# Moving the tile-4 product of the first three groups from GpSimd to the Vector engine, with the start-up order on the Scalar engine rearranged

A Trainium2 kernel in raw Bass, reviewed for correctness before it was run.

## The reference

~~~python
import numpy as np
import jax
import jax.numpy as jnp
def _softmax(x, axis=-1):
    return jax.nn.softmax(x, axis=axis)
def _gelu(x):
    return jax.nn.gelu(x, approximate=True)
def _silu(x):
    return jax.nn.silu(x)
def _sigmoid(x):
    return jax.nn.sigmoid(x)
def _layernorm(x, axis=-1, eps=1e-05):
    m = jnp.mean(x, axis=axis, keepdims=True)
    v = jnp.var(x, axis=axis, keepdims=True)
    return (x - m) / jnp.sqrt(v + eps)
def _scatter_add(tgt, idx, src, axis=0):
    return tgt.at[idx].add(src)
def _segment_sum(src, seg, n):
    return jax.ops.segment_sum(src, seg, n)
kernel_name = 'mk_rec_standalone_d1_rec_r8_120f6f'
def setup_inputs(seed: int=0):
    np.random.seed(seed)
    _w = jnp.asarray
    def _rec_inputs():
        import jax
        import jax.numpy as jnp
        _rk = jax.random.key(seed)
        r_x = -0.000611745 + 1.00059 * jax.random.normal(jax.random.fold_in(_rk, 1), (2048, 39, 16), jnp.float32)
        return r_x
    r_x = _rec_inputs()
    def _L0_rec_setup():
        import jax, jax.numpy as jnp
        import numpy as np
        key = jax.random.key(seed)
        k1, k2, k3 = jax.random.split(key, 3)
        B, M, D = (512, 39, 16)
        H = [128, 128]
        x = jax.random.normal(k1, (B, M, D), dtype=jnp.float32)
        W0 = jax.random.normal(k2, (1, M * M, H[0]), dtype=jnp.float32) * 0.05
        W1 = jax.random.normal(k3, (1, M * H[0], H[1]), dtype=jnp.float32) * 0.05
        return {'x': x, 'W0': W0, 'W1': W1}
    _L0_rec_all = _L0_rec_setup()
    _L0_rec_in = {k: v for k, v in _L0_rec_all.items() if k in ('W0', 'W1')}
    del _L0_rec_all
    return {'r_x': r_x, 'L0_rec_W0': _L0_rec_in['W0'], 'L0_rec_W1': _L0_rec_in['W1']}
def reference(r_x, L0_rec_W0, L0_rec_W1):
    import jax
    import jax.numpy as jnp
    def _L0_rec_ref(x, W0, W1):
        import jax, jax.numpy as jnp
        import numpy as np
        m = x.shape[1]
        x0 = x
        xk = x
        outs = []
        for W in (W0, W1):
            Hk = xk.shape[1]
            Hn = W.shape[-1]
            Wr = W.reshape(m, Hk, Hn)
            xk = jnp.einsum('bid,bjd,ijh->bhd', x0, xk, Wr)
            outs.append(xk)
        result = jnp.concatenate(outs, axis=1)
        return jnp.sum(result, axis=-1)
    y = _L0_rec_ref(r_x, L0_rec_W0, L0_rec_W1)
    return y
_drawn_inputs = setup_inputs
def setup_inputs(seed=0):
    import zlib
    import numpy as np
    out = dict(_drawn_inputs(seed))
    spreads = {}
    factors = {}
    for name, (base, spread) in spreads.items():
        noise = np.random.default_rng([zlib.crc32(name.encode()), seed]).standard_normal(out[name].shape)
        drawn = base * np.exp(spread * noise) if base else spread * noise
        out[name] = jnp.asarray(drawn.astype(out[name].dtype))
    for name, factor in factors.items():
        out[name] = (out[name] * factor).astype(out[name].dtype)
    return out
~~~

## The kernel before

This version passed the check below.

~~~python
from contextlib import ExitStack
import numpy as np
import concourse.bass as bass
from concourse import mybir
F32 = mybir.dt.float32
F32R = mybir.dt.float32r
ALU = mybir.AluOpType
COPY = mybir.ActivationFunctionType.Copy
SQUARE = mybir.ActivationFunctionType.Square
P = 128
B, M, D = 2048, 39, 16
H = 128
GC = 512
NG = B * D // GC
NT = 6
FULL = NT
TILES = NT + 1
HALF = M // 3
PLACE = {0: 0, 2: 1, 3: 2, 4: 3, 5: 4}
BOTH_RIGHT = 1
NR = len(PLACE)
PARTS = (slice(0, 2), slice(2, 4), slice(4, 5))
PART_OF = {0: 0, BOTH_RIGHT: 0, 2: 0, 3: 1, 4: 1, 5: 2}
STARS = (3, 4, 5)
LEFT = range(18, 30)
PICKED = range(14, 34)
SUB = 32
LO_ROW = 2 * SUB
NQ = GC // P
BQ = P // D
GB = GC // D
MI = M + 1
CB = 8
NB = CB * GC // D
NCH = NG // CB
IB = MI // CB
CP = CB // 2
DVE_PROD = (0, 2, 3, 5)
DVE_LOW = (0, 2, 3)
POOL_PROD = (1, 4)
POOL_LOW = (1, 4, 5)
PSUM_F = {0: 0, 2: 1, 3: 0}
BEFORE_IN_F = {0: (-1, 3), 2: (-1, 2), 3: (0, 0)}
SBUF_F = {5: 0, 1: 1, 4: 2}
ORDER = (*range(NT), FULL, FULL)
HIGH = (0, 1, 2, 4, 3, 5)
NU = len(PARTS)
W0_PART = 4
W0_FROM = {0: 1, W0_PART: 2, FULL: 3}
NW = 4
EARLY = 1
PIECES = -(-M // NW)
W1_SLOT = 6
WARM = 10
def rows_of(s, late):
    if s > CB:
        return range(0) if late else range(M - 1, M)
    cut = IB * (s - 1) + (EARLY if s > 1 else 0)
    return range(cut, min(IB * s, M - 1)) if late else range(IB * (s - 1), cut)
def piece(p):
    return slice(NW * p, min(NW * p + NW, M))
def pieces_before(row):
    return min(-(-row // NW), PIECES)
def triples():
    def point(x, i):
        return HALF * (i % 3) + x % HALF
    yield from ((point(x, 0), point(x, 1), point(x, 2)) for x in range(HALF))
    for x in range(HALF):
        for y in range(x + 1, HALF):
            for i in range(3):
                yield point(x, i), point(y, i), point((x + y) * (HALF + 1) // 2, i + 1)
def labels():
    system = list(triples())
    whole = {k * len(system) // P for k in range(P)}
    count = [0] * M
    rows = []
    for triple in (system[k] for k in sorted(whole)):
        apex = min(triple, key=lambda v: (count[v], v))
        count[apex] += 1
        rows.append((apex, *(v for v in triple if v != apex)))
    pairs = [(t[k], t[l]) for n, t in enumerate(system) if n not in whole
             for k, l in ((0, 1), (0, 2), (1, 2))]
    pairs += [(i, i) for i in range(M) if i not in LEFT]
    cap = [len(STARS) * c for c in count]
    held = {v: [] for v in range(M)}
    def settle(pair, tried):
        for v in pair:
            if v in tried:
                continue
            tried.add(v)
            if len(held[v]) < cap[v]:
                held[v].append(pair)
                return True
            for other in held[v]:
                if settle(other, tried):
                    held[v].remove(other)
                    held[v].append(pair)
                    return True
        return False
    for pair in pairs:
        assert settle(pair, set())
    out = []
    for apex, b, c in rows:
        out.append((apex, b, c, *(sum(held[apex].pop()) - apex for _ in STARS)))
    return np.array(out)
def pair_slots(of):
    for m, row in enumerate(of.tolist()):
        for t, k in PLACE.items():
            yield t, m, row[0], row[1 + k]
        yield BOTH_RIGHT, m, row[1 + PLACE[0]], row[1 + PLACE[2]]
def left_rows(u):
    n = len(PICKED)
    for k, i in enumerate(LEFT):
        yield SUB * u + PICKED.index(i), i, "high"
        yield SUB * u + n + k, i, "weight's low"
        yield LO_ROW + SUB * u + PICKED.index(i), i, "low"
def build(nc, xa, xb, xd, xpairs, w0a, w0b, w1, ident, out):
    with ExitStack() as ctx:
        def sb(name, shape, dt=F32):
            return ctx.enter_context(nc.sbuf_tensor(name, shape, dt))
        def ps(name, shape):
            return ctx.enter_context(nc.psum_tensor(name, shape, F32))
        def sem(name):
            return ctx.enter_context(nc.semaphore(name))
        w0h = sb("w0h", [P, NT, H], F32R)
        w0l = sb("w0l", [P, NT, H], F32R)
        w0q = sb("w0q", [P, 2, H], F32R)
        w1h = sb("w1h", [P, M, H], F32R)
        w1l = sb("w1l", [P, M, H], F32R)
        gh = sb("gh", [P, MI * NB], F32R)
        gl = sb("gl", [P, MI * NB], F32R)
        xs = sb("xs", [P, 2, GC])
        xr = sb("xr", [P, 2, NR, GC])
        xp = sb("xp", [P, GC])
        sq = sb("sq", [P, GC], F32R)
        fs = sb("fs", [P, len(SBUF_F), GC])
        fh = sb("fh", [P, NT, GC], F32R)
        fl = sb("fl", [P, NT, GC], F32R)
        x1 = sb("x1", [P, GC])
        x1th = sb("x1th", [P, NQ, H], F32R)
        x1tl = sb("x1tl", [P, NQ, H], F32R)
        xdr = sb("xdr", [P, 2, 2, NQ, MI])
        xdhl = sb("xdhl", [P, 2, 2, NQ, 2, MI], F32R)
        xbd = sb("xbd", [P, 2, BQ, NQ, 2, MI], F32R)
        w1r = sb("w1r", [P, NW, H])
        outs = sb("outs", [P, 2, NB])
        idn = sb("idn", [P, P])
        acc = ps("acc", [P, GC])
        fin = ps("fin", [P, GC])
        pg = ps("pg", [P, 2, GC])
        turn = ps("turn", [P, GC])
        xl = ps("xl", [P, GC])
        fp = ps("fp", [P, 2, GC])
        outs_as_w = outs[:, :, :].rearrange("p a b -> p (a b)").rearrange("p (t h) -> p t h", h=H)
        w0a_raw = [fs[:, SBUF_F[4], :].rearrange("p (t h) -> p t h", h=H),
                   w1r[:, :, :]]
        w0b_raw = [outs_as_w, x1[:, :].rearrange("p (t h) -> p t h", h=H)]
        ident_in = sem("ident_in")
        w0_sum = sem("w0_sum")
        w0_high = sem("w0_high")
        w0_ready = sem("w0_ready")
        xbd_zero = sem("xbd_zero")
        w1_in = sem("w1_in")
        w1_high = sem("w1_high")
        w1_ready = sem("w1_ready")
        w1_ready_dve = sem("w1_ready_dve")
        xs_in = [sem("xs_in0"), sem("xs_in1")]
        xr_in = [[sem(f"xr_in{u}{s}") for s in range(2)] for u in range(NU)]
        xp_in = sem("xp_in")
        xl_ready = sem("xl_ready")
        sq_high = sem("sq_high")
        sq_ready = sem("sq_ready")
        xd_in = [sem("xd_in0"), sem("xd_in1")]
        xd_high = sem("xd_high")
        xd_low = sem("xd_low")
        xbd_in = [sem("xbd_in0"), sem("xbd_in1")]
        prod_dve = sem("prod_dve")
        prod_pool = sem("prod_pool")
        high_done = sem("high_done")
        low_dve = sem("low_dve")
        low_pool = sem("low_pool")
        main_done = sem("main_done")
        x1_ready = sem("x1_ready")
        turned = sem("turned")
        x1t_high = sem("x1t_high")
        x1t_low = sem("x1t_low")
        g_done = sem("g_done")
        g_high = sem("g_high")
        g_low = sem("g_low")
        fin_done = sem("fin_done")
        out1_ready = sem("out1_ready")
        out2_ready = sem("out2_ready")
        outs_dma = sem("outs_dma")
        w0a_in = [sem("w0a_in0"), sem("w0a_in1")]
        w0b_in = [outs_dma, sem("w0b_in1")]
        def halves(p):
            a, b = piece(p).start, piece(p).stop
            cut = (a + b + 1) // 2
            return slice(a, cut), slice(cut, b)
        def w1_raw(p):
            return w1r[:, 0:piece(p).stop - piece(p).start, :]
        def tile_n(g, t):
            return TILES * g + t + 1
        def nth_of(tiles, g, t):
            return len(tiles) * g + tiles.index(t) + 1
        def nth(j, gi):
            return CB // 2 * j + gi // 2 + 1
        def f_at(t):
            return fp[:, PSUM_F[t], :] if t in PSUM_F else fs[:, SBUF_F[t], :]
        def wait_product(eng, g, t):
            if t in POOL_PROD:
                eng.wait_ge(prod_pool, nth_of(POOL_PROD, g, t))
            else:
                eng.wait_ge(prod_dve, nth_of(DVE_PROD, g, t))
        def wait_high(eng, g, t):
            eng.wait_ge(high_done, nth_of(HIGH, g, t))
        def wait_low(eng, g, t):
            if t in POOL_LOW:
                eng.wait_ge(low_pool, nth_of(POOL_LOW, g, t))
            else:
                eng.wait_ge(low_dve, nth_of(DVE_LOW, g, t))
        def g_at(g_buf, odd, gi, q):
            bs = slice(q * BQ, (q + 1) * BQ)
            if odd:
                return g_buf.rearrange("p (m i b) -> p m i b", m=CB, b=GB)[:, gi % CB, :, bs]
            return g_buf.rearrange("p (u m r b) -> p m u r b", u=CB, m=CB, b=GB)[:, gi % CB, :, :, bs]
        def g_row(g_buf, odd, i):
            if odd:
                return g_buf.rearrange("p (m i b) -> p i m b", m=CB, b=GB)[:, i, :, :]
            return g_buf.rearrange("p (u m r b) -> p u r m b", u=CB, m=CB, b=GB)[:, i // IB, i % IB, :, :]
        def x1t_at(g):
            if g == NG - 1:
                return [part[:, 0, :].rearrange("p (q h) -> p q h", h=H) for part in (fh, fl)]
            return x1th, x1tl
        def g_bank(g, q):
            if g == NG - 1:
                return (fp[:, 0, :], fp[:, 1, :], xl[:, :], acc[:, :])[q]
            return pg[:, q % 2, :]
        def g_psum(g, odd, q):
            rows = g_bank(g, q).rearrange("p (b i) -> p b i", b=BQ)[:, :, 0:MI]
            if odd:
                return rows.rearrange("p b i -> p i b")
            return rows.rearrange("p b (u r) -> p u r b", r=IB)
        block = ctx.enter_context(nc.Block())
        @block.sync
        def _(sp):
            def load_x(j, gi):
                sp.dma_start(xs[:, gi % 2, :], xa[CB * j + gi]).then_inc(xs_in[gi % 2], 16)
            def load_right(j, gi, u):
                sp.dma_start(xr[:, gi % 2, PARTS[u], :], xb[CB * j + gi][:, PARTS[u], :])\
                  .then_inc(xr_in[u][gi % 2], 16)
            def load_pair(pn):
                sp.dma_start(xp[:, :], xpairs[pn]).then_inc(xp_in, 16)
            def load_xd(g):
                sp.dma_start(xdr[:, g % 2, :, :, :], xd[g]).then_inc(xd_in[g % 2], 16)
            def w0a_load(k):
                sp.dma_start(w0a_raw[k], w0a[:, W0_PART * k:W0_PART * k + W0_PART, :]).then_inc(w0a_in[k], 16)
            def w0b_load(k):
                sp.dma_start(w0b_raw[k], w0b[:, W0_PART * k:W0_PART * k + W0_PART, :]).then_inc(w0b_in[k], 16)
            def w1_load(p):
                if p:
                    sp.wait_ge(w1_ready, p)
                    sp.wait_ge(w1_ready_dve, p)
                else:
                    sp.wait_ge(w0_ready, 3)
                sp.dma_start(w1_raw(p), w1[:, piece(p), :]).then_inc(w1_in, 16)
            def blocks(g, gi, first):
                if first and gi < 2:
                    sp.wait_ge(xbd_zero, 1)
                else:
                    sp.wait_ge(g_done, NQ * (g - 1))
                if first and gi == 0:
                    sp.wait_ge(main_done, 1)
                s = gi % 2
                for b in range(0, BQ, 2):
                    rows = slice(D * b, D * b + 2 * D)
                    sp.dma_start(xbd[rows, s, b:b + 2, :, :, :].rearrange("p b q s i -> p (b q s i)").bitcast(F32),
                                 xdhl[rows, s, :, :, :, :].rearrange("p b q s i -> p (b q s i)").bitcast(F32))\
                      .then_inc(xbd_in[s], 16)
            def send(c):
                sp.wait_ge(out1_ready, c + 1)
                sp.wait_ge(out2_ready, c + 1)
                sp.dma_start(out[c], outs[:, :, :]).then_inc(outs_dma, 16)
            def send_half(c, k):
                sp.wait_ge((out1_ready, out2_ready)[k], c + 1)
                sp.dma_start(out[c][:, k, :], outs[:, k, :]).then_inc(outs_dma, 16)
            def chunk(j, first, second, last):
                for gi in range(CB):
                    g = CB * j + gi
                    more2 = not (last and gi + 2 >= CB)
                    more3 = not (last and gi + 3 >= CB)
                    if more3:
                        wait_product(sp, g + 1, 4)
                        wait_product(sp, g + 1, 2)
                        load_x(j, gi + 3)
                        load_right(j, gi + 3, 0)
                    blocks(g, gi, first)
                    if gi % 2 == 0 and more2:
                        sp.wait_ge(sq_ready, CP * j + gi // 2 + 1)
                        load_pair(CP * j + gi // 2 + 1)
                    if more3:
                        wait_product(sp, g + 1, 3)
                        load_right(j, gi + 3, 1)
                    if more3:
                        wait_product(sp, g + 1, 5)
                        load_right(j, gi + 3, 2)
                    if not (last and gi + 1 >= CB):
                        sp.wait_ge(xd_low, g + 2)
                    if more3:
                        load_xd(g + 3)
                    if (first or second) and 0 <= g + 1 - W1_SLOT < PIECES:
                        w1_load(g + 1 - W1_SLOT)
                    if gi == 2 and not (first or second):
                        send(j - 2)
            load_x(0, 0)
            load_right(0, 0, 0)
            w0a_load(0)
            w0b_load(0)
            load_right(0, 0, 1)
            load_right(0, 0, 2)
            w0a_load(1)
            w0b_load(1)
            load_pair(0)
            load_x(0, 1)
            load_right(0, 1, 0)
            load_right(0, 1, 1)
            load_right(0, 1, 2)
            load_xd(0)
            sp.dma_start(idn[:, :], ident).then_inc(ident_in, 16)
            load_xd(1)
            wait_product(sp, 0, 4)
            wait_product(sp, 0, 2)
            load_x(0, 2)
            load_right(0, 2, 0)
            wait_product(sp, 0, 3)
            load_right(0, 2, 1)
            wait_product(sp, 0, 5)
            load_right(0, 2, 2)
            sp.wait_ge(xd_low, 1)
            load_xd(2)
            chunk(0, True, False, False)
            chunk(1, False, True, False)
            for j in range(2, NCH - 1):
                chunk(j, False, False, False)
            chunk(NCH - 1, False, False, True)
            send(NCH - 2)
            send_half(NCH - 1, 0)
            send_half(NCH - 1, 1)
            sp.wait_ge(outs_dma, 16 * (NCH + 2))
        @block.tensor
        def _(pe):
            def main(j, gi, t, fresh):
                g = CB * j + gi
                if t == 0 and not fresh:
                    pe.wait_ge(x1_ready, g)
                if fresh and t in W0_FROM:
                    pe.wait_ge(w0_ready, W0_FROM[t])
                if t == FULL:
                    if gi % 2 == 0:
                        pe.wait_ge(sq_ready, CP * j + gi // 2 + 1)
                    nc.tensor.matmul(acc[:, :], w0q[:, gi % 2, :], sq[:, :], start=False, stop=True)\
                      .then_inc(main_done, 1)
                    return
                wait_high(pe, g, t)
                wait_low(pe, g, t)
                nc.tensor.matmul(acc[:, :], w0h[:, t, :], fh[:, t, :], start=t == 0, stop=False)
                nc.tensor.matmul(acc[:, :], w0l[:, t, :], fh[:, t, :], start=False, stop=False)
                nc.tensor.matmul(acc[:, :], w0h[:, t, :], fl[:, t, :], start=False, stop=False)\
                  .then_inc(main_done, 1)
            def fill_turn(g, fresh):
                pe.wait_ge(x1_ready, g + 1)
                if fresh:
                    pe.wait_ge(ident_in, 16)
                else:
                    pe.wait_ge(x1t_low, g)
                for q in range(NQ):
                    last = nc.tensor.transpose(turn[:, q * H:(q + 1) * H], x1[:, q * P:(q + 1) * P], idn[:, :])
                last.then_inc(turned, 1)
            def warm_up():
                pe.wait_ge(xbd_zero, 1)
                zeros = xbd[:, 0, :, :, :, :].rearrange("p b q s i -> p (b q s i)")
                for _ in range(WARM):
                    nc.tensor.matmul(acc[:, :], zeros[:, 0:H], zeros[:, 0:GC], start=True, stop=True)
            def g_tile(j, gi, q, fresh):
                g = CB * j + gi
                s = gi % 2
                if q == 0:
                    pe.wait_ge(x1t_low, g + 1)
                    pe.wait_ge(xbd_in[s], 16 * (BQ // 2) * nth(j, gi))
                if g < NG - 1 and not (fresh and q < 2):
                    pe.wait_ge(g_low, NQ * g + q - 1)
                o = g_bank(g, q).rearrange("p (b i) -> p b i", b=BQ)[:, :, 0:MI]
                xh, xlo = xbd[:, s, :, q, 0, :], xbd[:, s, :, q, 1, :]
                th, tl = x1t_at(g)
                nc.tensor.matmul(o, th[:, q, :], xh, start=True, stop=False)
                nc.tensor.matmul(o, th[:, q, :], xlo, start=False, stop=False)
                nc.tensor.matmul(o, tl[:, q, :], xh, start=False, stop=True).then_inc(g_done, 1)
            def final(c, odd, rows, fresh):
                if not rows:
                    return
                if rows[0] == 0:
                    pe.wait_ge(g_low, CB * NQ * (c + 1))
                    if not fresh:
                        pe.wait_ge(out2_ready, c)
                if fresh:
                    pe.wait_ge(w1_ready, pieces_before(rows[-1] + 1))
                    pe.wait_ge(w1_ready_dve, pieces_before(rows[-1] + 1))
                o = fin[:, 0:NB]
                for i in rows:
                    h, lo = g_row(gh, odd, i), g_row(gl, odd, i)
                    nc.tensor.matmul(o, w1h[:, i, :], h, start=i == 0, stop=False)
                    nc.tensor.matmul(o, w1l[:, i, :], h, start=False, stop=False)
                    last = nc.tensor.matmul(o, w1h[:, i, :], lo, start=False, stop=i == M - 1)
                    if i == M - 1:
                        last.then_inc(fin_done, 1)
            def last_rows(j, gi, first, second, odd, late):
                if gi and not first:
                    final(j - 1, not odd, rows_of(gi, late), second)
                if not gi and not (first or second):
                    final(j - 2, odd, rows_of(CB, late), False)
            def last_row(j, gi, first, second, odd):
                if gi == 1 and not (first or second):
                    final(j - 2, odd, rows_of(CB + 1, False), False)
            def chunk(j, first, second, last, odd):
                for gi in range(CB):
                    g = CB * j + gi
                    fresh = first and gi == 0
                    last_row(j, gi, first, second, odd)
                    if not (first and gi < 2):
                        for q in (0, 1):
                            g_tile(j, gi - 2, q, first and gi == 2)
                    last_rows(j, gi, first, second, odd, False)
                    main(j, gi, 0, fresh)
                    main(j, gi, 1, fresh)
                    if not (first and gi < 2):
                        for q in (2, 3):
                            g_tile(j, gi - 2, q, False)
                    main(j, gi, 2, fresh)
                    if not fresh:
                        fill_turn(g - 1, first and gi == 1)
                    main(j, gi, 3, fresh)
                    main(j, gi, 4, fresh)
                    main(j, gi, 5, fresh)
                    last_rows(j, gi, first, second, odd, True)
                    main(j, gi, FULL, fresh)
            warm_up()
            chunk(0, True, False, False, False)
            chunk(1, False, True, False, True)
            for j in range(2, NCH - 1):
                chunk(j, False, False, False, j % 2 == 1)
            chunk(NCH - 1, False, False, True, True)
            for q in (0, 1):
                g_tile(NCH - 1, CB - 2, q, False)
            final(NCH - 2, False, range(IB * (CB - 1), M - 2), False)
            fill_turn(NG - 1, False)
            for q in (2, 3):
                g_tile(NCH - 1, CB - 2, q, False)
            final(NCH - 2, False, range(M - 2, M), False)
            for q in range(NQ):
                g_tile(NCH - 1, CB - 1, q, False)
            final(NCH - 1, True, range(M), False)
        @block.scalar
        def _(act):
            def high(g, t, fresh):
                if not fresh:
                    act.wait_ge(main_done, tile_n(g - 1, t))
                wait_product(act, g, t)
                nc.scalar.activation(fh[:, t, :], f_at(t), COPY).then_inc(high_done, 1)
            def left_out(j, gi, fresh):
                g = CB * j + gi
                act.wait_ge(xs_in[gi % 2], 16 * nth(j, gi))
                if not fresh:
                    act.wait_ge(prod_dve, len(DVE_PROD) * g)
                nc.scalar.activation(xl[:, :], xs[:, gi % 2, :], COPY).then_inc(xl_ready, 1)
            def squares(pn, fresh):
                act.wait_ge(xp_in, 16 * (pn + 1))
                if not fresh:
                    act.wait_ge(main_done, tile_n(2 * pn - 1, FULL))
                nc.scalar.activation(sq[:, :], xp[:, :], SQUARE).then_inc(sq_high, 1)
                act.wait_ge(sq_high, 2 * pn + 1)
                nc.scalar.activation(xp[LO_ROW:P, :], xp[LO_ROW:P, :], SQUARE).then_inc(sq_high, 1)
            def x1_out(g, fresh):
                act.wait_ge(main_done, tile_n(g, FULL))
                if fresh:
                    act.wait_ge(w0_ready, 3)
                else:
                    act.wait_ge(turned, g)
                nc.scalar.activation(x1[:, :], acc[:, :], COPY).then_inc(x1_ready, 1)
            def xd_split(j, gi, fresh):
                g = CB * j + gi
                act.wait_ge(xd_in[gi % 2], 16 * nth(j, gi))
                if not fresh:
                    act.wait_ge(xbd_in[gi % 2], 16 * (BQ // 2) * (nth(j, gi) - 1))
                nc.scalar.activation(xdhl[:, gi % 2, :, :, 0, :], xdr[:, gi % 2, :, :, :], COPY).then_inc(xd_high, 1)
            def turned_high(g):
                act.wait_ge(turned, g + 1)
                nc.scalar.activation(x1t_at(g)[0][:, :, :], turn[:, :].rearrange("p (q h) -> p q h", h=H), COPY)\
                  .then_inc(x1t_high, 1)
            def g_high_part(j, gi, q, odd, held):
                act.wait_ge(g_done, NQ * (CB * j + gi) + q + 1)
                if held is not None:
                    act.wait_ge(out1_ready, held)
                nc.scalar.activation(g_at(gh, odd, gi, q), g_psum(CB * j + gi, odd, q), COPY).then_inc(g_high, 1)
            def final_out(c):
                act.wait_ge(fin_done, c + 1)
                act.wait_ge(outs_dma, 16 * (c + 1))
                nc.scalar.activation(outs[:, 1, :], fin[:, 0:NB], COPY).then_inc(out2_ready, 1)
            def w1_high_part(p):
                act.wait_ge(w1_in, 16 * (p + 1))
                nc.scalar.activation(w1h[:, piece(p), :], w1_raw(p), COPY).then_inc(w1_high, 1)
            def chunk(j, first, second, last, odd):
                for gi in range(CB):
                    g = CB * j + gi
                    prev = not (first and gi == 0)
                    prev2 = not (first and gi < 2)
                    more = not (last and gi == CB - 1)
                    was_odd = odd if gi > 1 else not odd
                    if prev and not (first and gi == 1):
                        x1_out(g - 1, False)
                    if gi == 1 and not (first or second):
                        final_out(j - 2)
                    if prev2:
                        g_high_part(j, gi - 2, 0, was_odd, j - 1 if gi == 1 else None)
                        g_high_part(j, gi - 2, 1, was_odd, None)
                    if more:
                        high(g + 1, 0, False)
                    if first and gi == 0:
                        x1_out(0, True)
                    if gi % 2 == 0 and prev:
                        squares(CP * j + gi // 2, False)
                    if prev2:
                        g_high_part(j, gi - 2, 2, was_odd, None)
                    if more:
                        high(g + 1, 1, False)
                    if prev2:
                        g_high_part(j, gi - 2, 3, was_odd, None)
                    if more:
                        high(g + 1, 2, False)
                    if prev:
                        turned_high(g - 1)
                    if more:
                        xd_split(j, gi + 1, first and gi == 0)
                    if (first or second) and 0 <= g - W1_SLOT < PIECES:
                        w1_high_part(g - W1_SLOT)
                    if more:
                        high(g + 1, 4, False)
                        high(g + 1, 3, False)
                    if more:
                        high(g + 1, 5, False)
                    if not (last and gi + 2 >= CB):
                        left_out(j, gi + 2, False)
            left_out(0, 0, True)
            high(0, 0, True)
            act.wait_ge(w0_sum, 1)
            nc.scalar.activation(w0h[:, 0:W0_PART, :], w0a_raw[0], COPY).then_inc(w0_high, 1)
            high(0, 1, True)
            high(0, 2, True)
            high(0, 4, True)
            high(0, 3, True)
            act.wait_ge(w0_sum, 2)
            nc.scalar.activation(w0h[:, W0_PART:NT, :], w0a_raw[1][:, 0:NT - W0_PART, :], COPY).then_inc(w0_high, 1)
            nc.scalar.activation(x1th[:, 0:2, :], w0a_raw[1][:, NT - W0_PART:W0_PART, :], COPY).then_inc(w0_high, 1)
            nc.scalar.activation(w0q[:, :, :], w0b_raw[1][:, NT - W0_PART:W0_PART, :], COPY).then_inc(w0_high, 1)
            high(0, 5, True)
            squares(0, True)
            xd_split(0, 0, True)
            left_out(0, 1, False)
            chunk(0, True, False, False, False)
            chunk(1, False, True, False, True)
            for j in range(2, NCH - 1):
                chunk(j, False, False, False, j % 2 == 1)
            chunk(NCH - 1, False, False, True, True)
            x1_out(NG - 1, False)
            for q in (0, 1):
                g_high_part(NCH - 1, CB - 2, q, True, None)
            turned_high(NG - 1)
            for q in (2, 3):
                g_high_part(NCH - 1, CB - 2, q, True, None)
            final_out(NCH - 2)
            for q in range(NQ):
                g_high_part(NCH - 1, CB - 1, q, True, NCH - 1 if q == 0 else None)
            final_out(NCH - 1)
        @block.vector
        def _(dve):
            def product(j, gi, t, fresh):
                g = CB * j + gi
                if t == DVE_PROD[0]:
                    dve.wait_ge(xl_ready, g + 1)
                dve.wait_ge(xr_in[PART_OF[t]][gi % 2], 16 * nth(j, gi))
                dg, dt = BEFORE_IN_F.get(t, (-1, t))
                if not (fresh and dg < 0):
                    wait_low(dve, g + dg, dt)
                nc.vector.tensor_tensor(f_at(t), xl[:, :], xr[:, gi % 2, PLACE[t], :], ALU.mult).then_inc(prod_dve, 1)
            def low(g, t):
                wait_high(dve, g, t)
                nc.vector.tensor_tensor(fl[:, t, :], f_at(t), fh[:, t, :], ALU.subtract).then_inc(low_dve, 1)
            def squares_low(pn):
                dve.wait_ge(sq_high, 2 * pn + 2)
                nc.vector.tensor_tensor(sq[LO_ROW:P, :], xp[LO_ROW:P, :], sq[LO_ROW:P, :], ALU.subtract)\
                  .then_inc(sq_ready, 1)
            def turned_low(g):
                dve.wait_ge(x1t_high, g + 1)
                th, tl = x1t_at(g)
                nc.vector.tensor_tensor(tl[:, :, :], turn[:, :].rearrange("p (q h) -> p q h", h=H),
                                        th[:, :, :], ALU.subtract).then_inc(x1t_low, 1)
            def g_low_part(j, gi, q, odd):
                dve.wait_ge(g_high, NQ * (CB * j + gi) + q + 1)
                nc.vector.tensor_tensor(g_at(gl, odd, gi, q), g_psum(CB * j + gi, odd, q), g_at(gh, odd, gi, q),
                                        ALU.subtract).then_inc(g_low, 1)
            def w1_low_part(p):
                dve.wait_ge(w1_high, p + 1)
                rows = halves(p)[1]
                nc.vector.tensor_tensor(w1l[:, rows, :], w1_raw(p)[:, rows.start - piece(p).start:, :], w1h[:, rows, :],
                                        ALU.subtract).then_inc(w1_ready_dve, 1)
            def chunk(j, first, last, odd):
                for gi in range(CB):
                    g = CB * j + gi
                    prev = not (first and gi == 0)
                    prev2 = not (first and gi < 2)
                    more = not (last and gi == CB - 1)
                    was_odd = odd if gi > 1 else not odd
                    if more:
                        product(j, gi + 1, 0, False)
                    if prev2:
                        g_low_part(j, gi - 2, 0, was_odd)
                        g_low_part(j, gi - 2, 1, was_odd)
                    if more:
                        product(j, gi + 1, 2, False)
                        low(g + 1, 0)
                        product(j, gi + 1, 3, False)
                    if gi % 2 == 0 and prev:
                        squares_low(CP * j + gi // 2)
                    if prev2:
                        g_low_part(j, gi - 2, 2, was_odd)
                    if more:
                        product(j, gi + 1, 5, False)
                    if prev2:
                        g_low_part(j, gi - 2, 3, was_odd)
                    if more:
                        low(g + 1, 2)
                    if prev:
                        turned_low(g - 1)
                    if 0 <= g - W1_SLOT < PIECES:
                        w1_low_part(g - W1_SLOT)
                    if more:
                        low(g + 1, 3)
            product(0, 0, 0, True)
            dve.wait_ge(w0a_in[0], 16)
            dve.wait_ge(w0b_in[0], 16)
            nc.vector.tensor_tensor(w0a_raw[0], w0a_raw[0], w0b_raw[0], ALU.add).then_inc(w0_sum, 1)
            low(0, 0)
            dve.wait_ge(w0_high, 1)
            nc.vector.tensor_tensor(w0l[:, 0:W0_PART, :], w0a_raw[0], w0h[:, 0:W0_PART, :], ALU.subtract)\
              .then_inc(w0_ready, 1)
            product(0, 0, 2, True)
            product(0, 0, 3, True)
            low(0, 2)
            product(0, 0, 5, True)
            dve.wait_ge(w0a_in[1], 16)
            dve.wait_ge(w0b_in[1], 16)
            two = w0a_raw[1][:, 0:NT - W0_PART, :]
            nc.vector.tensor_tensor(two, two, w0b_raw[1][:, 0:NT - W0_PART, :], ALU.add).then_inc(w0_sum, 1)
            low(0, 3)
            dve.wait_ge(w0_high, 2)
            nc.vector.tensor_tensor(w0l[:, W0_PART:NT, :], two, w0h[:, W0_PART:NT, :], ALU.subtract)\
              .then_inc(w0_ready, 1)
            dve.wait_ge(w0_high, 4)
            last_lo = w0b_raw[1][:, NT - W0_PART:W0_PART, :]
            nc.vector.tensor_tensor(last_lo, last_lo, w0q[:, :, :], ALU.subtract).then_inc(w0_sum, 1)
            dve.wait_ge(w0_sum, 3)
            nc.vector.tensor_tensor(w0q[:, :, :], last_lo, x1th[:, 0:2, :], ALU.add).then_inc(w0_ready, 1)
            squares_low(0)
            chunk(0, True, False, False)
            chunk(1, False, False, True)
            for j in range(2, NCH - 1):
                chunk(j, False, False, j % 2 == 1)
            chunk(NCH - 1, False, True, True)
            for q in (0, 1):
                g_low_part(NCH - 1, CB - 2, q, True)
            turned_low(NG - 1)
            for q in (2, 3):
                g_low_part(NCH - 1, CB - 2, q, True)
            for u in range(NQ):
                g_low_part(NCH - 1, CB - 1, u, True)
        @block.gpsimd
        def _(pool):
            def product(j, gi, t, fresh):
                g = CB * j + gi
                if t == BOTH_RIGHT:
                    left, place = xr[:, gi % 2, PLACE[0], :], PLACE[2]
                else:
                    pool.wait_ge(xs_in[gi % 2], 16 * nth(j, gi))
                    left, place = xs[:, gi % 2, :], PLACE[t]
                pool.wait_ge(xr_in[PART_OF[t]][gi % 2], 16 * nth(j, gi))
                if not fresh:
                    wait_low(pool, g - 1, t)
                nc.gpsimd.tensor_tensor(f_at(t), xr[:, gi % 2, place, :], left, ALU.mult).then_inc(prod_pool, 1)
            def low(g, t):
                wait_high(pool, g, t)
                nc.gpsimd.tensor_tensor(fl[:, t, :], f_at(t), fh[:, t, :], ALU.subtract).then_inc(low_pool, 1)
            def xd_split(g, gi):
                pool.wait_ge(xd_high, g + 1)
                nc.gpsimd.tensor_tensor(xdhl[:, gi % 2, :, :, 1, :], xdr[:, gi % 2, :, :, :],
                                        xdhl[:, gi % 2, :, :, 0, :], ALU.subtract).then_inc(xd_low, 1)
            def w1_low_part(p):
                pool.wait_ge(w1_high, p + 1)
                rows = halves(p)[0]
                nc.gpsimd.tensor_tensor(w1l[:, rows, :], w1_raw(p)[:, 0:rows.stop - rows.start, :], w1h[:, rows, :],
                                        ALU.subtract).then_inc(w1_ready, 1)
            def first_out(c, odd):
                pool.wait_ge(g_low, CB * NQ * (c + 1))
                pool.wait_ge(outs_dma, 16 * (c + 1))
                nc.gpsimd.tensor_tensor(outs[:, 0, :].rearrange("p (m b) -> p m b", m=CB), g_row(gh, odd, M),
                                        g_row(gl, odd, M), ALU.add).then_inc(out1_ready, 1)
            def chunk(j, first, second, last, odd):
                for gi in range(CB):
                    g = CB * j + gi
                    more = not (last and gi == CB - 1)
                    if more:
                        product(j, gi + 1, 1, False)
                        product(j, gi + 1, 4, False)
                    if g:
                        low(g, 5)
                    if more:
                        low(g + 1, 1)
                        xd_split(g + 1, gi + 1)
                    if (first or second) and 0 <= g - W1_SLOT < PIECES:
                        w1_low_part(g - W1_SLOT)
                    if more:
                        low(g + 1, 4)
                    if gi == 5 and not first:
                        first_out(j - 1, not odd)
            nc.gpsimd.memset(xbd[:, :, :, :, :, :].rearrange("p u b q s i -> p (u b q s i)").bitcast(F32), 0.0)\
              .then_inc(xbd_zero, 1)
            product(0, 0, 1, True)
            low(0, 1)
            pool.wait_ge(w0_ready, 1)
            product(0, 0, 4, True)
            low(0, 4)
            low(0, 5)
            xd_split(0, 0)
            chunk(0, True, False, False, False)
            chunk(1, False, True, False, True)
            for j in range(2, NCH - 1):
                chunk(j, False, False, False, j % 2 == 1)
            chunk(NCH - 1, False, False, True, True)
            first_out(NCH - 1, True)
def kernel(r_x, L0_rec_W0, L0_rec_W1):
    import concourse.bacc as bacc
    from concourse.bass_utils import run_bass_kernel_spmd
    x = np.asarray(r_x)
    w0 = np.asarray(L0_rec_W0).reshape(M, M, H)
    w1 = np.asarray(L0_rec_W1).reshape(M, H, H)
    xt = x.transpose(1, 0, 2).reshape(M, NG, GC)
    of = labels()
    xa = np.ascontiguousarray(xt[of[:, 0]].transpose(1, 0, 2))
    rows = [*PICKED, *LEFT]
    xpairs = np.ascontiguousarray(np.tile(xt[rows].reshape(SUB, NG // 2, 2, GC).transpose(1, 2, 0, 3)
                                          .reshape(NG // 2, 2 * SUB, GC), (1, 2, 1)))
    xo = np.ones((B * D, MI), x.dtype)
    xo[:, 0:M] = x.transpose(0, 2, 1).reshape(B * D, M)
    xd = np.zeros((NG, P // (2 * D), 2, D, 2, NQ, MI), x.dtype)
    for v in range(2):
        xd[:, :, v, :, v] = xo.reshape(NG, NQ, P // (2 * D), 2, D, MI)[:, :, :, v].transpose(0, 2, 3, 1, 4)
    xd = xd.reshape(NG, P, 2, NQ, MI)
    w0a = np.zeros((P, len(ORDER), H), w0.dtype)
    w0b = np.zeros((P, len(ORDER), H), w0.dtype)
    for t, m, i, j in pair_slots(of):
        w0a[m, ORDER.index(t)] = w0[i, j]
        if i != j:
            w0b[m, ORDER.index(t)] = w0[j, i]
    for u in range(2):
        for m, i, what in left_rows(u):
            (w0b if what == "weight's low" else w0a)[m, ORDER.index(FULL) + u] = w0[i, i]
    xb = np.ascontiguousarray(xt[of[:, 1:].T].transpose(2, 1, 0, 3))
    arrays = {
        "xa": xa, "xb": xb, "xd": xd, "xpairs": xpairs,
        "w0a": w0a, "w0b": w0b, "w1": np.ascontiguousarray(w1.transpose(1, 0, 2)),
        "ident": np.eye(P, dtype=np.float32),
    }
    nc = bacc.Bacc("TRN2", target_bir_lowering=False, num_devices=1, dynamic_dma_scratch_size=1024)
    args = [nc.dram_tensor(f"{n}_dram", a.shape, F32, kind="ExternalInput").ap() for n, a in arrays.items()]
    out = nc.dram_tensor("out_dram", (NCH, P, 2, NB), F32, kind="ExternalOutput").ap()
    build(nc, *args, out)
    r = run_bass_kernel_spmd(nc, [{f"{n}_dram": a for n, a in arrays.items()}], core_ids=[0])
    got = r.results[0]["out_dram"]
    return np.ascontiguousarray(got.transpose(0, 3, 2, 1)).reshape(B, 2 * H)
~~~

## The change

At the start of the kernel GpSimd is busy with the zero fill of `xbd` and its first products and low parts, so tile 4 arrives late and holds up the pipeline. For groups below `DVE_FIRST = 3` the Vector engine now computes tile 4 from `xl` and `xr`, counting on a new semaphore `prod_first`. `wait_product` picks the right semaphore and corrects the GpSimd count, and `left_out` also waits for the extra reader of `xl`. In the Scalar engine's prologue, `high(0, 1)` and `high(0, 5)` move ahead of weight copies.

~~~diff
--- before.py
+++ after.py
@@ -37,8 +37,9 @@
 CP = CB // 2
 DVE_PROD = (0, 2, 3, 5)
 DVE_LOW = (0, 2, 3)
 POOL_PROD = (1, 4)
+DVE_FIRST = 3
 POOL_LOW = (1, 4, 5)
 PSUM_F = {0: 0, 2: 1, 3: 0}
 BEFORE_IN_F = {0: (-1, 3), 2: (-1, 2), 3: (0, 0)}
 SBUF_F = {5: 0, 1: 1, 4: 2}
@@ -175,8 +176,9 @@
         xd_low = sem("xd_low")
         xbd_in = [sem("xbd_in0"), sem("xbd_in1")]
         prod_dve = sem("prod_dve")
         prod_pool = sem("prod_pool")
+        prod_first = sem("prod_first")
         high_done = sem("high_done")
         low_dve = sem("low_dve")
         low_pool = sem("low_pool")
         main_done = sem("main_done")
@@ -207,10 +209,12 @@
             return CB // 2 * j + gi // 2 + 1
         def f_at(t):
             return fp[:, PSUM_F[t], :] if t in PSUM_F else fs[:, SBUF_F[t], :]
         def wait_product(eng, g, t):
-            if t in POOL_PROD:
-                eng.wait_ge(prod_pool, nth_of(POOL_PROD, g, t))
+            if t == POOL_PROD[1] and g < DVE_FIRST:
+                eng.wait_ge(prod_first, g + 1)
+            elif t in POOL_PROD:
+                eng.wait_ge(prod_pool, nth_of(POOL_PROD, g, t) - min(g + (t == POOL_PROD[1]), DVE_FIRST))
             else:
                 eng.wait_ge(prod_dve, nth_of(DVE_PROD, g, t))
         def wait_high(eng, g, t):
             eng.wait_ge(high_done, nth_of(HIGH, g, t))
@@ -470,8 +474,10 @@
                 g = CB * j + gi
                 act.wait_ge(xs_in[gi % 2], 16 * nth(j, gi))
                 if not fresh:
                     act.wait_ge(prod_dve, len(DVE_PROD) * g)
+                    if g <= DVE_FIRST:
+                        wait_product(act, g - 1, POOL_PROD[1])
                 nc.scalar.activation(xl[:, :], xs[:, gi % 2, :], COPY).then_inc(xl_ready, 1)
             def squares(pn, fresh):
                 act.wait_ge(xp_in, 16 * (pn + 1))
                 if not fresh:
@@ -550,19 +556,19 @@
                     if not (last and gi + 2 >= CB):
                         left_out(j, gi + 2, False)
             left_out(0, 0, True)
             high(0, 0, True)
+            high(0, 1, True)
             act.wait_ge(w0_sum, 1)
             nc.scalar.activation(w0h[:, 0:W0_PART, :], w0a_raw[0], COPY).then_inc(w0_high, 1)
-            high(0, 1, True)
             high(0, 2, True)
             high(0, 4, True)
             high(0, 3, True)
             act.wait_ge(w0_sum, 2)
             nc.scalar.activation(w0h[:, W0_PART:NT, :], w0a_raw[1][:, 0:NT - W0_PART, :], COPY).then_inc(w0_high, 1)
+            high(0, 5, True)
             nc.scalar.activation(x1th[:, 0:2, :], w0a_raw[1][:, NT - W0_PART:W0_PART, :], COPY).then_inc(w0_high, 1)
             nc.scalar.activation(w0q[:, :, :], w0b_raw[1][:, NT - W0_PART:W0_PART, :], COPY).then_inc(w0_high, 1)
-            high(0, 5, True)
             squares(0, True)
             xd_split(0, 0, True)
             left_out(0, 1, False)
             chunk(0, True, False, False, False)
@@ -590,8 +596,16 @@
                 dg, dt = BEFORE_IN_F.get(t, (-1, t))
                 if not (fresh and dg < 0):
                     wait_low(dve, g + dg, dt)
                 nc.vector.tensor_tensor(f_at(t), xl[:, :], xr[:, gi % 2, PLACE[t], :], ALU.mult).then_inc(prod_dve, 1)
+            def first_product(j, gi):
+                g, t = CB * j + gi, POOL_PROD[1]
+                if g == 0:
+                    dve.wait_ge(w0_ready, 1)
+                else:
+                    wait_low(dve, g - 1, t)
+                dve.wait_ge(xr_in[PART_OF[t]][gi % 2], 16 * nth(j, gi))
+                nc.vector.tensor_tensor(f_at(t), xl[:, :], xr[:, gi % 2, PLACE[t], :], ALU.mult).then_inc(prod_first, 1)
             def low(g, t):
                 wait_high(dve, g, t)
                 nc.vector.tensor_tensor(fl[:, t, :], f_at(t), fh[:, t, :], ALU.subtract).then_inc(low_dve, 1)
             def squares_low(pn):
@@ -627,8 +641,10 @@
                     if more:
                         product(j, gi + 1, 2, False)
                         low(g + 1, 0)
                         product(j, gi + 1, 3, False)
+                    if g + 1 < DVE_FIRST:
+                        first_product(j, gi + 1)
                     if gi % 2 == 0 and prev:
                         squares_low(CP * j + gi // 2)
                     if prev2:
                         g_low_part(j, gi - 2, 2, was_odd)
@@ -653,8 +669,9 @@
             nc.vector.tensor_tensor(w0l[:, 0:W0_PART, :], w0a_raw[0], w0h[:, 0:W0_PART, :], ALU.subtract)\
               .then_inc(w0_ready, 1)
             product(0, 0, 2, True)
             product(0, 0, 3, True)
+            first_product(0, 0)
             low(0, 2)
             product(0, 0, 5, True)
             dve.wait_ge(w0a_in[1], 16)
             dve.wait_ge(w0b_in[1], 16)
@@ -717,8 +734,9 @@
                     g = CB * j + gi
                     more = not (last and gi == CB - 1)
                     if more:
                         product(j, gi + 1, 1, False)
+                    if more and g + 1 >= DVE_FIRST:
                         product(j, gi + 1, 4, False)
                     if g:
                         low(g, 5)
                     if more:
@@ -733,10 +751,8 @@
             nc.gpsimd.memset(xbd[:, :, :, :, :, :].rearrange("p u b q s i -> p (u b q s i)").bitcast(F32), 0.0)\
               .then_inc(xbd_zero, 1)
             product(0, 0, 1, True)
             low(0, 1)
-            pool.wait_ge(w0_ready, 1)
-            product(0, 0, 4, True)
             low(0, 4)
             low(0, 5)
             xd_split(0, 0)
             chunk(0, True, False, False, False)
~~~

## The check

The check is the build for the chip, then a run in the instruction-level simulator with its race detector on. The run must end, and the outputs must be finite and agree with the reference within bounds. The ways it can end:

A. it passes
B. a data race: two accesses to the same memory (SBUF, PSUM or DRAM) that nothing orders, a PSUM bank conflict among them
C. a semaphore race: a wait that different increments can meet, or an increment or clear that is not ordered with a wait and can change what the wait sees
D. deadlock or hang: instructions wait on each other for ever, whether the build finds the cycle, the simulator stops, or the run times out
E. NaN or inf turns up in an output or on the way
F. wrong values: finite, but they differ from the reference by more than the check allows
G. a read of memory that was never written or still holds another tile's data, or an access out of bounds
H. the build refuses the kernel: no space, an operand or instruction that the hardware rules do not allow, or a check of the builder such as low-precision accumulation
I. the chip stops the program with an error

## The review, before the run

**Counts.** GpSimd now increments `prod_pool` once per group for g = 0..2 and twice from g = 3. The formula gives 1, 2, 3 for t=1 at g=0..2, then 4 and 5 for t=1 and t=4 at g=3. These match. `prod_first` reaches 1, 2, 3, and `g + 1 < DVE_FIRST` emits exactly groups 1 and 2 after the prologue's group 0. `low_pool` keeps its order 1, 4, 5, and `high_done` still follows `HIGH`.

**`fs` slot of tile 4, also `w0a_raw[0]`.** `first_product(0, 0)` waits `w0_ready` ≥ 1. The DVE reached that point after `w0_high` ≥ 1, so both readers of the raw weights are done. Later groups wait `low_pool` ≥ 3(g-1)+2, which follows `high` through `high_done`. Safe.

**`xl`.** `left_out` for g = 1..3 waits `prod_dve` ≥ 4g and `prod_first` ≥ g, so the fifth reader is covered. The operands are one PSUM and one SBUF input with an SBUF output. Safe.

**`xs`.** For g < 3 only ACT reads it. `xl_ready` carries that read to the DVE and then to SP before `load_x`. Safe.

**Deadlock.** `high(0, 1)` needs only the first GpSimd product. `high(0, 4)` needs `first_product(0, 0)`, which waits on nothing later than `w0_high` 1. `high(0, 5)` needs `product(0, 0, 5)`, issued before the DVE waits for the second weight sum's consumers. No cycle.

**`xr`, part 0: the least trusted place.** Slots 0 and 1 are read by DVE products 0 and 2, and also by GpSimd's product 1: `left, place = xr[:, gi % 2, PLACE[0], :], PLACE[2]`. SP refills them with `load_right(j, gi + 3, 0)` after only `wait_product(sp, g + 1, 4)` and `wait_product(sp, g + 1, 2)`.

Before the change the tile-4 wait was on `prod_pool`. GpSimd increments it for tile 1 before tile 4, so the wait also covered tile 1's reads. Now, for g + 1 < 3, it is `prod_first`, a DVE semaphore, and says nothing by itself about tile 1. The Trainium skill's "DMA: Bandwidth & Descriptors" says that any semaphore wait happens on the issuing sequencer, so SP's waits must supply the order.

- Group 0 survives by another path. Product 1 raises `prod_pool`, which `high(0, 1)` awaits. That now precedes the `w0h` copy, whose `w0_high` 1 the DVE awaits before `first_product(0, 0)`.
- Group 1: SP at gi = 0 has `prod_first` ≥ 2, `prod_dve` ≥ 6 and `xd_low` ≥ 1. `first_product(0, 1)` waits `low_pool` ≥ 2, which is `low(0, 4)`. The DVE also waited `high_done` ≥ 7, and ACT's `high(1, 0)` comes before `high(1, 1)`, the wait that would see this product. `xd_low` 1 is `xd_split(0, 0)`. All the GpSimd events in that history precede `product(0, 1, 1)` in GpSimd's program. Nothing orders its read of `xr[:, 1, 0:2, :]` before the DMA of `load_right(0, 3, 0)` into the same bytes.
- Group 2 has the same hole. `xd_low` ≥ 2 and `low_pool` ≥ 5 (`low(1, 4)`) both precede `product(0, 2, 1)`, while `load_right(0, 4, 0)` rewrites `xr[:, 0, 0:2, :]`.
- From group 3 the wait is `prod_pool` ≥ 5 or more, and the old order returns.

GpSimd may usually finish first in time, so values could come out right, but the write-after-read is unordered and a race detector should report it.

**Semaphore side.** The second load on `xr_in[0][1]` is issued after `prod_dve` 6, whose DVE product already waited for the first load's 16. GpSimd's wait for 16 is therefore met only by the first load. This is a data race, not a semaphore race.

**Numerics.** ACT's copy of `xs` into fp32 PSUM gives the same factor, so the product is unchanged. No new uninitialised read appears.

A wait on `prod_pool` for tile 1 before `load_right(…, 0)` would close it.

Chances: A 9, B 84, C 3, D 1, E 0, F 2, G 1, H 0, I 0.

Forecast: B.

## The result

The version failed with a data race.

~~~text
RaceCondition: Single-core race (core 0)
WRITE(xr) without proper synchronization with prior op READ(xr) which is Pool instruction #12, but this WRITE is only synchronized with Pool instructions through #11. The current op is SDMA packets on HWDGE queue of SP (qSPDynamicHW) engines 0,1,2,3,4,5,6,7,8,9,10,11,12,13,14,15 (#22 on engine 0).
Prior Instruction I-10288 :  PL TensorTensor wait:S[low_pool]>=1 out=[dt.float32@fs_set+512:[[1536, 128], [1, 512]]] in=[dt.float32@xr_set+3072:[[5120, 128], [1, 512]], dt.float32@xr_set+2560:[[5120, 128], [1, 512]]] op=AluOpType.mult  update:S[prod_pool]++1
Current Instruction I-81 :  SP DMACopy out=[dt.float32@xr_set+2560:[[5120, 128], [1, 1024]]] in=[dt.float32@xb_dram_set+983040:[[2560, 128], [1, 1024]]] queue=qSPDynamicHW mode=Copy oob_is_err=True cce_op=AluOpType.bypass single_packet=False ant_dge_precooked=True  update:S[xr_in01]+=16
~~~

## The repair

A later version passed the same check. Against the failing version:

~~~diff
--- before.py
+++ after.py
@@ -296,6 +296,8 @@
                     if more3:
                         wait_product(sp, g + 1, 4)
                         wait_product(sp, g + 1, 2)
+                        if g + 1 < DVE_FIRST:
+                            wait_product(sp, g + 1, BOTH_RIGHT)
                         load_x(j, gi + 3)
                         load_right(j, gi + 3, 0)
                     blocks(g, gi, first)
@@ -332,11 +334,11 @@
             load_xd(0)
             sp.dma_start(idn[:, :], ident).then_inc(ident_in, 16)
             load_xd(1)
-            wait_product(sp, 0, 4)
             wait_product(sp, 0, 2)
+            wait_product(sp, 0, BOTH_RIGHT)
             load_x(0, 2)
             load_right(0, 2, 0)
-            wait_product(sp, 0, 3)
+            wait_product(sp, 0, 4)
             load_right(0, 2, 1)
             wait_product(sp, 0, 5)
             load_right(0, 2, 2)
~~~

## Which parts matter

Each of these was run through the same check:

- only the part of the repair at lines 299 to 299 (from `load_x(j, gi + 3)`) of the failing version: passed the check
- only the part of the repair at lines 335 to 339 (from `wait_product(sp, 0, 4)`) of the failing version: failed with a data race, as before

## Why

**The fault.** Tile 1 (`BOTH_RIGHT`) is a GpSimd product that reads two places of `xr`: `left, place = xr[:, gi % 2, PLACE[0], :], PLACE[2]`. Those are exactly part 0 of `xr`, which SP refills with `load_right(j, gi + 3, 0)`. In the chunk loop the two waits placed directly ahead of that load are `wait_product(sp, g + 1, 4)` and `wait_product(sp, g + 1, 2)`. SP had no wait of its own for tile 1.

Before the change, tile 4 was also a GpSimd product and followed tile 1 in GpSimd's program. For group 1 the tile-4 wait was `prod_pool` ≥ 4, which needs tile 1's increment, the third. The change sends tile 4 of groups below `DVE_FIRST` to `prod_first`, a Vector engine count. SP's wait then says nothing by itself about tile 1.

**Matching the message.**
- The reader waits `S[low_pool]>=1`. For tile 1, `wait_low(pool, g - 1, t)` gives 3(g-1)+1, so g = 1.
- It writes `fs_set+512`, slot 1, which is tile 1. It reads `xr_set` at 2560 and 3072, slot 1, places 0 and 1. This is `product(0, 1, 1)`.
- The writer's source is `xb_dram_set+983040`. One group is 128 × 2560 = 327680 elements, so this is group 3. It writes 1024 elements from 2560. This is `load_right(0, 3, 0)`, issued at gi = 0 of the first chunk.

**What SP knew by then.** It held `prod_first` ≥ 2, `prod_dve` ≥ 6 and `xd_low` ≥ 1. `first_product(0, 1)` waits for `low(0, 4)`. The Vector engine had also waited for `high(1, 0)`, which the Scalar engine issues before `high(1, 1)`, the step that awaits tile 1.

The latest GpSimd event among these is `xd_split(0, 0)`, the data instruction directly before `product(0, 1, 1)`. That agrees with the tool: ordered through #11, racing with #12.

**The repair.** The added lines are `if g + 1 < DVE_FIRST:` and `wait_product(sp, g + 1, BOTH_RIGHT)`, before `load_x(j, gi + 3)`. For group 1 the wait is `prod_pool` ≥ 3 − 1 = 2, and for group 2 it is 5 − 2 = 3. Each is tile 1's own increment. From group 3 tile 4 is on `prod_pool` again and follows tile 1. This part alone passed. It orders the read before the overwrite, so it cures the fault and does not merely silence the check.

The prologue edits alone failed with a data race, as before, and are not needed for the check. Group 0 was already ordered, because `high(0, 1)` awaits tile 1 and now precedes the `w0h` copy. That copy raises `w0_high`, which the Vector engine awaits before `first_product(0, 0)`. The new prologue wait on tile 1 makes the order direct. Moving the tile-4 wait to `load_right(0, 2, 1)` in place of the tile-3 wait is also sound, since `first_product(0, 0)` follows `product(0, 0, 3)` on the same engine.

**Not settled.** Only the group 1 pair is reported. By reading, group 2 has the same hole: `low(1, 4)` and `xd_split(1, 1)` both precede `product(0, 2, 1)`, and `load_right(0, 4, 0)` rewrites slot 0. A repair covering group 1 alone was not run. How the tool numbers GpSimd instructions up to 12 is not shown either.

## On a chip

It could do harm: if `product(0, 1, 1)` ran late, the DMA could replace group 1's rows with group 3's under it and give wrong values. The page "DMA: Bandwidth & Descriptors" of the Trainium skill says that DMA engines do not wait on semaphores and that waits happen on the issuing sequencer, so nothing else would hold the write back. No chip run is shown, and whether the timing ever allows the overwrite is open.

## The review in hindsight

The review was right about letter, buffer and cause. The deciding step was to ask what else the old tile-4 wait had covered: "GpSimd increments it for tile 1 before tile 4, so the wait also covered tile 1's reads."

It then traced what SP's waits at gi = 0 imply and found that the GpSimd events in that history all precede `product(0, 1, 1)` in GpSimd's program. It named `load_right(0, 3, 0)` as the racing write, the pair the tool reported.

It also closed group 0 through `high(0, 1)` and `w0_high`. The run with only the chunk-loop wait, which passed, bears that out. Its proposed wait on `prod_pool` for tile 1 is the part of the repair that passed alone. No real flaw shows. Its claim about group 2 is sound by reading, but no run shows it separately.

## What to carry to other kernels

When work moves from one engine to another, list every wait on the old engine's semaphore and ask which earlier instructions of that engine it also covered through program order. Here one wait for tile 4 had silently protected tile 1's reads, and retargeting it to a Vector engine count dropped that cover. Before each DMA that reuses a buffer, name all readers of those bytes and find a wait on the issuing engine that covers each one. Do this for every trip on which the new path is taken, because the steady-state trips may still be safe.
